# A change to a kernel

A Trainium2 kernel in Tile for eight cores. Each change is traced through the code before it is run; then its result is given, and at the end why.

## The inputs

From the reference program:

~~~python
kernel_name = 'mk_xattn_ffn_d1_seqx_r8_1ece05'
~~~

The reference program's inputs, by name, type and shape, before any split over the cores:

~~~text
x: bfloat16 [16, 256, 128]
ctx_768: bfloat16 [16, 64, 96]
L0_xattn_Wq: bfloat16 [128, 128]
L0_xattn_bq: bfloat16 [128]
L0_xattn_Wk: bfloat16 [96, 128]
L0_xattn_bk: bfloat16 [128]
L0_xattn_Wv: bfloat16 [96, 128]
L0_xattn_bv: bfloat16 [128]
L0_xattn_Wo: bfloat16 [128, 128]
L0_xattn_bo: bfloat16 [128]
L0_ffn_gate_w: bfloat16 [64, 128]
L0_ffn_gate_bias: bfloat16 [64]
L0_ffn_eg_w: bfloat16 [64, 64, 128]
L0_ffn_eu_w: bfloat16 [64, 64, 128]
L0_ffn_ed_w: bfloat16 [64, 128, 64]
L0_ffn_sg_w: bfloat16 [128, 128]
L0_ffn_su_w: bfloat16 [128, 128]
L0_ffn_sd_w: bfloat16 [128, 128]
~~~

## The kernel

This version passes the check below.

~~~python
import contextlib
import ml_dtypes
import numpy as np
import concourse.bass as bass
from concourse import mybir
from concourse.libnrt import PhysicalAddress, get_dma_mask_from_physical, logical_to_physical_core_id
BF = mybir.dt.bfloat16
F32 = mybir.dt.float32
I32 = mybir.dt.int32
ACT = mybir.ActivationFunctionType
ALU = mybir.AluOpType
AX = mybir.AxisListType
ENG = mybir.EngineType
RG = [list(range(8))]
SHARD = ("core_a", "core_b", "hbm")
SCALE = 1.0 / float(np.sqrt(8.0))
NFIX = 8
NLATE = 32 - NFIX
POOL = (0, 1, 2, 3, 4)
CACT = (5, 6, 7)
NEX = 6
LIMIT = 60.0
SAFE = "the value is a sum of one-hot products with a table of valid offsets"
def input_shard_spec():
    return {
        "x": (SHARD, None, None),
        "ctx_768": (SHARD, None, None),
        "L0_ffn_eg_w": (SHARD, None, None),
        "L0_ffn_eu_w": (SHARD, None, None),
        "L0_ffn_ed_w": (SHARD, None, None),
    }
C_SEL, C_ONE, C_M4, C_IO, C_TL, C_TU, C_EC, C_H, C_END = 0, 256, 320, 324, 388, 452, 516, 518, 534
def _consts():
    c = np.zeros((128, C_END), np.float32)
    for r in range(4):
        for hh in range(4):
            pp, s2 = divmod(hh, 2)
            o = C_SEL + pp * 128 + s2 * 64
            c[32 * r + hh, o : o + 64] = -1.0
    for p in range(128):
        s2 = p // 64
        for pp in range(2):
            o = C_ONE + pp * 32 + pp * 16 + s2 * 8
            c[p, o : o + 8] = 1.0
        c[p, C_M4 + (p % 32) // 8] = 1.0
        c[p, C_H + p // 8] = 1.0
    c[:, C_IO : C_IO + 64] = np.arange(64)[None]
    e = np.arange(64)
    c[:64, C_TL : C_TL + 64] = e[None, :] < e[:, None]
    c[:64, C_TU : C_TU + 64] = e[:, None] < e[None, :]
    c[:64, C_EC] = 128 * e
    c[:, C_EC + 1] = 1.0
    return c.astype(ml_dtypes.bfloat16)
def bc(ap, dim, n):
    shape = list(ap.shape)
    shape[dim] = n
    return ap.broadcast_to(shape)
def kernel(tc, ins, outs):
    nc = tc.nc
    out = outs[0]
    const_d = nc.inline_tensor(_consts(), name="kconst")
    ident_d = nc.inline_tensor(np.eye(128).astype(ml_dtypes.bfloat16), name="kident")
    x, ctx = ins["x"], ins["ctx_768"]
    with tc.sbuf_pool(name="sb", bufs=1) as sb:
        nc.scalar.preload_act_table_set("natural_log_exp_and_others")
        xs = sb.tile([128, 2, 2, 128], BF, name="xs")
        gu_raw = sb.tile([128, 8, 128], BF, name="gu_raw")
        d_raw = sb.tile([128, 8, 64], BF, name="d_raw")
        ctx_s = sb.tile([128, 96], BF, name="ctx_s")
        cst = sb.tile([128, C_END], BF, name="cst")
        idt = sb.tile([128, 128], BF, name="idt")
        bqf = sb.tile([128, 1], F32, name="bqf")
        wq = sb.tile([128, 128], BF, name="wq")
        wk = sb.tile([96, 128], BF, name="wk")
        wv = sb.tile([96, 128], BF, name="wv")
        wo = sb.tile([128, 128], BF, name="wo")
        bqk = sb.tile([128, 2], BF, name="bqk")
        rows = sb.tile([1, 2, 128], BF, name="rows")
        sh_raw = sb.tile([128, 3, 128], BF, name="sh_raw")
        gw_raw = sb.tile([64, 128], BF, name="gw_raw")
        gb = sb.tile([128, 64], BF, name="gb")
        gbc = sb.tile([64, 1], BF, name="gbc")
        sp = nc.sync.dma_start
        sp(out=xs[:].rearrange("p b j h -> p b (j h)"), in_=x.rearrange("b (p j) h -> p b (j h)", j=2))
        sp(out=idt[:], in_=ident_d[:, :])
        sp(out=ctx_s[:], in_=ctx.rearrange("b s c -> (b s) c"))
        sp(out=wk[:], in_=ins["L0_xattn_Wk"][:, :])
        sp(out=wq[:], in_=ins["L0_xattn_Wq"][:, :])
        sp(out=gu_raw[0:64], in_=ins["L0_ffn_eg_w"].rearrange("e i h -> i e h"))
        sp(out=gu_raw[64:128], in_=ins["L0_ffn_eu_w"].rearrange("e i h -> i e h"))
        sp(out=wv[:], in_=ins["L0_xattn_Wv"][:, :])
        sp(out=d_raw[:], in_=ins["L0_ffn_ed_w"].rearrange("e h i -> h e i"))
        sp(out=wo[:], in_=ins["L0_xattn_Wo"][:, :])
        sp(out=rows[:, 1], in_=ins["L0_xattn_bo"].rearrange("(o p) -> o p", o=1))
        sp(out=gw_raw[:], in_=ins["L0_ffn_gate_w"][:, :])
        for i, n in enumerate(("sg", "su", "sd")):
            sp(out=sh_raw[:, i], in_=ins[f"L0_ffn_{n}_w"][:, :])
        po = nc.gpsimd.dma_start
        po(out=cst[:], in_=const_d[:, :])
        po(out=bqk[:, 1:2], in_=ins["L0_xattn_bk"].rearrange("(p o) -> p o", o=1))
        po(out=bqk[:, 0:1], in_=ins["L0_xattn_bq"].rearrange("(p o) -> p o", o=1))
        po(out=rows[:, 0], in_=ins["L0_xattn_bv"].rearrange("(o p) -> o p", o=1))
        po(out=gb[:], in_=bc(ins["L0_ffn_gate_bias"].rearrange("(o e) -> o e", o=1), 0, 128))
        po(out=gbc[:], in_=ins["L0_ffn_gate_bias"].rearrange("(p o) -> p o", o=1))
        ident = idt[:]
        eps = sb.tile([128, 1], F32, name="eps")
        nc.vector.memset(eps[:], 1e-5)
        zer = sb.tile([128, 512], BF, name="zer")
        nc.vector.memset(zer[:], 0.0)
        ones1 = sb.tile([1, 128], BF, name="ones1")
        nc.vector.memset(ones1[:], 1.0)
        vbd = sb.tile([128, 2, 8, 32], BF, name="vbd")
        nc.vector.memset(vbd[:], 0.0)
        combT = sb.tile([128, 512], BF, name="combT")
        nc.vector.memset(combT[64:128], 0.0)
        ex = sb.tile([128, NFIX, 2, 64], BF, name="ex")
        nc.vector.memset(ex[64:128], 0.0)
        exl = sb.tile([128, NEX, 2, 64], BF, name="exl")
        nc.vector.memset(exl[64:128], 0.0)
        prm2 = sb.tile([128, 48], BF, name="prm2")
        nc.vector.memset(prm2[64:128], 0.0)
        biasp = sb.tile([128, 64], F32, name="biasp")
        my_gu = sb.tile([128, 1024], BF, name="my_gu")
        my_d = sb.tile([128, 1024], BF, name="my_d")
        all_gu = sb.tile([128, 8, 1024], BF, name="all_gu")
        all_d = sb.tile([128, 8, 1024], BF, name="all_d")
        w_gu = sb.tile([128, NFIX, 2, 2, 64], BF, name="w_gu")
        w_gul = sb.tile([128, NLATE, 2, 2, 64], BF, name="w_gul")
        w_d = [sb.tile([128, 128], BF, name=f"w_d{j}") for j in range(NFIX)]
        w_dl = sb.tile([128, NLATE, 128], BF, name="w_dl")
        shT = sb.tile([128, 448], BF, name="shT")
        x2h = sb.tile([128, 512], BF, name="x2h")
        res = sb.tile([128, 512], BF, name="res")
        got = [sb.tile([128, 512], BF, name=f"got{r}") for r in range(1, 8)]
        cnt_i = sb.tile([1, 2], I32, name="cnt_i")
        late_i = sb.tile([1, 48], I32, name="late_i")
        rank = sb.tile([64, 1], F32, name="rank")
        agu = all_gu[:].rearrange("p r f -> p (r f)")
        ad = all_d[:].rearrange("p r f -> p (r f)")
        def gather_gu(w, off, j, s2):
            return nc.gpsimd.tensor_copy(w[:, j, :, s2], agu[:, bass.ds(off, 128)].rearrange("p (g i) -> p g i", g=2))
        def gather_d(w, off, j, s2):
            ps = slice(64 * s2, 64 * s2 + 64)
            return nc.gpsimd.tensor_copy((w[j][ps] if isinstance(w, list) else w[ps, j]), ad[ps, bass.ds(off, 128)])
        def fetch_d(w, off, j, s2):
            ps = slice(64 * s2, 64 * s2 + 64)
            return nc.sync.dma_start(out=(w[j][ps] if isinstance(w, list) else w[ps, j]), in_=ad[ps, bass.ds(off, 128)])
        with tc.psum_pool(name="px", bufs=1) as px, tc.sbuf_pool(name="sm", bufs=1) as sm, tc.manual_schedule(engines={ENG.PE, ENG.Activation, ENG.DVE, ENG.SP, ENG.Pool}):
            def ring(shape, dt, name):
                return px.tile(shape, dt, name=name, tag="s", bufs=4)
            def one(tag, shape, dt, name):
                return px.tile(shape, dt, name=name, tag=tag, bufs=1)
            V, A, T = nc.vector, nc.scalar, nc.tensor
            x2 = px.tile([128, 4, 128], F32, name="x2")
            x2f = x2[:].rearrange("p t h -> p (t h)")
            def half(b):
                return slice(256 * b, 256 * b + 256)
            def ln_tiles(n, name):
                return [sb.tile([128, n] + sfx, F32, name=k + name) for k, sfx in (("st", [6]), ("mv", [2]), ("rs", []))]
            def rstd(rs, mv):
                A.activation(rs[:], mv[:, :, 1], ACT.Ln, bias=eps[:])
                A.activation(rs[:], rs[:], ACT.Exp, scale=-0.5)
            def warm(tag, n, cols=512):
                junk = ring([128, 512], F32, "junk") if tag == "s" else one(tag, [128, 512], F32, "junk")
                for _ in range(n):
                    T.matmul(junk[:, 0:cols], zer[:, 0:128], zer[:, 0:cols], start=True, stop=True)
            xn = sb.tile([128, 4, 128], BF, name="xn")
            xT = sb.tile([128, 512], BF, name="xT")
            qT = sb.tile([128, 512], BF, name="qT")
            kT = sb.tile([128, 2, 64], BF, name="kT")
            cT = sb.tile([96, 2, 2, 64], BF, name="cT")
            kbd = sb.tile([128, 2, 4, 64], BF, name="kbd")
            ln1 = [ln_tiles(2, f"a{b}") for b in range(2)]
            xT_ps = [None, None]
            q_ps = [None, None]
            def stats(b):
                st, mv, _ = ln1[b]
                for j in range(2):
                    V.bn_stats(st[:, j], xs[:, b, j])
                for j in range(2):
                    V.bn_aggr(mv[:, j], st[:, j])
            def norm(b, j):
                _, mv, rs = ln1[b]
                V.tensor_scalar(xn[:, 2 * b + j], xs[:, b, j], mv[:, j, 0:1], rs[:, j : j + 1], ALU.subtract, ALU.mult)
            def x_T(b):
                xT_ps[b] = ring([128, 256], BF, "xT_ps")
                for j in range(2):
                    T.transpose(xT_ps[b][:, 128 * j : 128 * j + 128], xn[:, 2 * b + j], ident)
            def q_mm(b):
                q_ps[b] = ring([128, 256], F32, "q_ps")
                T.matmul(q_ps[b][:], wq[:], xT[:, half(b)], start=True, stop=True)
            def k_bd(b):
                (G if b else V).tensor_tensor(kbd[:, b], bc(kT[:, b].unsqueeze(1), 1, 4), bc(cst[:, C_M4 : C_M4 + 4].unsqueeze(2), 2, 64), ALU.mult)
            G = nc.gpsimd
            gbf = sb.tile([64, 1], F32, name="gbf")
            r_gt = sb.tile([64, 64], F32, name="r_gt")
            r_eq = sb.tile([64, 64], F32, name="r_eq")
            prm = sb.tile([64, 64], BF, name="prm")
            ix_i = sb.tile([1, 64], I32, name="ix_i")
            rk = sb.tile([64, 1], F32, name="rk")
            stack = contextlib.ExitStack()
            G.tensor_copy(bqf[:], bqk[:, 0:1])
            cc = stack.enter_context(tc.collective(replica_groups=RG, shared_outs=[all_gu[:], all_d[:]], sems=2))
            qk_m = sb.tile([128, 3], F32, name="qk_m")
            qk_b = sb.tile([128, 1], BF, name="qk_b")
            bnd = sb.tile([1, 1], F32, name="bnd")
            bnd_i = sb.tile([1, 1], I32, name="bnd_i")
            def amax(i, ap):
                V.tensor_reduce(qk_m[:, i : i + 1], ap, AX.X, ALU.max, apply_absolute_value=True)
            warm("moe", 6)
            stats(0)
            cT_ps = one("r", [96, 128], BF, "cT_ps")
            T.transpose(cT_ps[:], ctx_s[:], ident)
            rstd(*ln1[0][:0:-1])
            A.copy(cT[:], bc(cT_ps[:].rearrange("c (b s) -> c b s", b=2).unsqueeze(2), 2, 2))
            stats(1)
            rstd(*ln1[1][:0:-1])
            T.matmul(x2f, ident, xs[:].rearrange("p b j h -> p (b j h)"), start=True, stop=True, skip_group_check=True)
            k_ps = one("c", [128, 2, 64], F32, "k_ps")
            T.matmul(k_ps[:], wk[:], cT[:, :, 0], start=True, stop=True)
            A.activation(kT[:], k_ps[:], ACT.Identity, bias=bqk[:, 1:2])
            norm(0, 0)
            norm(0, 1)
            x_T(0)
            warm("moe", 1)
            norm(1, 0)
            V.tensor_copy(xT[:, half(0)], xT_ps[0][:])
            norm(1, 1)
            q_mm(0)
            x_T(1)
            A.activation(qT[:, half(0)], q_ps[0][:], ACT.Identity, bias=bqk[:, 0:1])
            k_bd(0)
            k_bd(1)
            G.tensor_copy(gbf[:], gbc[:])
            G.tensor_scalar(r_gt[:], gb[0:64], gbf[:], None, ALU.is_gt)
            G.tensor_scalar(r_eq[:], gb[0:64], gbf[:], None, ALU.is_equal)
            amax(2, kT[:].rearrange("p b s -> p (b s)"))
            V.tensor_copy(xT[:, half(1)], xT_ps[1][:])
            tp = one("moe", [128, 8, 128], BF, "tp")
            for e in range(8):
                T.transpose(tp[:, e], gu_raw[:, e], ident)
            q_mm(1)
            amax(0, qT[:, half(0)])
            V.tensor_scalar(qT[:, half(1)], q_ps[1][:], bqf[:], None, ALU.add)
            V.tensor_copy(my_gu[:], tp[:].rearrange("p e f -> p (e f)"))
            amax(1, qT[:, half(1)])
            V.scalar_tensor_tensor(qk_b[:], qk_m[:, 0:1], qk_m[:, 1:2], qk_m[:, 2:3], ALU.max, ALU.mult)
            pT = sb.tile([128, 2, 4, 2, 256], BF, name="pT")
            def scores_T(b, r, m=None):
                rr = slice(32 * r, 32 * r + 32)
                e_ps = ring([128, 2, 256], F32, "e_ps")
                for pp in range(2):
                    T.matmul(e_ps[:, pp], kbd[rr, b, 2 * pp : 2 * pp + 2].rearrange("p h k -> p (h k)"), qT[rr, half(b)], start=True, stop=m is None, tile_position=(32 * r, 0))
                    if m is not None:
                        T.matmul(e_ps[:, pp], cst[rr, C_SEL + 128 * pp : C_SEL + 128 * pp + 128], m[rr, half(b)], start=False, stop=True, tile_position=(32 * r, 0))
                A.activation(pT[:, b, r], e_ps[:], ACT.Exp, scale=SCALE)
            for r in range(3):
                scores_T(0, r)
            warm("r", 2)
            scores_T(0, 3)
            scores_T(1, 0)
            v_ps = one("c", [128, 2, 128], F32, "v_ps")
            for b in range(2):
                T.matmul(v_ps[:, b], cT[:, b].rearrange("c u s -> c (u s)"), wv[:], start=True, stop=False)
                T.matmul(v_ps[:, b], ones1[:], rows[:, 0], start=False, stop=True)
            cc.remote_dma_broadcast_einops(all_gu[:], my_gu[:], remote_sem=cc.sems[0], repeat="R p f -> S p R f")
            G.tensor_tensor(r_eq[:], r_eq[:], cst[0:64, C_TL : C_TL + 64], ALU.mult)
            G.tensor_tensor(r_eq[:], r_eq[:], r_gt[:], ALU.add)
            G.tensor_scalar(biasp[:], gb[:], 0.5, None, ALU.add)
            scores_T(1, 1)
            bd_ps = one("r", [1, 16], F32, "bd_ps")
            T.matmul(bd_ps[:, 0:16], qk_b[:], cst[:, C_H : C_H + 16], start=True, stop=True)
            def v_bd(b):
                vv = v_ps[:, b].rearrange("k (r q d) -> k r q d", r=4, q=4)
                vb = vbd[:, b].rearrange("k p c -> k (p c)").rearrange("k (r z) -> k r z", r=4)
                for s2 in range(2):
                    ps = slice(64 * s2, 64 * s2 + 64)
                    for pp in range(2):
                        o = pp * 48 + s2 * 8
                        V.tensor_copy(vb[ps, :, o : o + 8], vv[ps, :, 2 * pp + s2])
            scores_T(1, 2)
            scores_T(1, 3)
            tp2 = one("moe", [128, 8, 128], BF, "tp2")
            for e in range(8):
                for s2 in range(2):
                    T.transpose(tp2[64 * s2 : 64 * s2 + 64, e], d_raw[:, e], ident)
            v_bd(0)
            V.tensor_reduce(bnd[:], bd_ps[:, 0:16], AX.X, ALU.max)
            V.tensor_scalar(bnd_i[:], bnd[:], LIMIT / SCALE, None, ALU.is_gt)
            v_bd(1)
            sT_ps = one("r", [128, 448], BF, "sT_ps")
            for i in range(3):
                T.transpose(sT_ps[:, 128 * i : 128 * i + 128], sh_raw[:, i], ident)
            T.transpose(sT_ps[:, 384:448], gw_raw[:], idt[0:64, 0:64])
            _, (big,) = nc.values_load_multi_w_load_instructions(bnd_i[0:1, 0:1], min_val=0, max_val=1, skip_runtime_bounds_check_because=SAFE)
            with tc.If(big > 0):
                m_sb = sb.tile([128, 4, 4, 32], BF, name="m_sb")
                mT = sb.tile([128, 512], BF, name="mT")
                V.memset(m_sb[:], 0.0)
                for b in range(2):
                    for r in range(4):
                        rr = slice(32 * r, 32 * r + 32)
                        s_ps = ring([128, 2, 256], F32, "s_ps")
                        for j in range(2):
                            t = 2 * b + j
                            T.matmul(s_ps[:, j], qT[rr, 128 * t : 128 * t + 128], kbd[rr, b].rearrange("p h k -> p (h k)"), start=True, stop=True, tile_position=(32 * r, 0))
                        V.tensor_reduce(m_sb[:, 2 * b : 2 * b + 2, r, 0:4], s_ps[:].rearrange("p j (h k) -> p j h k", h=4), AX.X, ALU.max)
                    mT_ps = ring([128, 256], BF, "mT_ps")
                    for j in range(2):
                        T.transpose(mT_ps[:, 128 * j : 128 * j + 128], m_sb[:, 2 * b + j].rearrange("p r c -> p (r c)"), ident)
                    A.copy(mT[:, half(b)], mT_ps[:])
                    for r in range(4):
                        scores_T(b, r, mT)
            at = sb.tile([128, 512], BF, name="at")
            rd = sb.tile([128, 512], F32, name="rd")
            xn2 = sb.tile([128, 4, 128], BF, name="xn2")
            ln2 = [ln_tiles(2, f"b{b}") for b in range(2)]
            hold = {}
            def attend_mm(b):
                den_ps = ring([128, 256], F32, "den_ps")
                for pp in range(2):
                    for r in range(4):
                        T.matmul(den_ps[32 * r : 32 * r + 32], cst[:, C_ONE + 32 * pp : C_ONE + 32 * pp + 32], pT[:, b, r, pp], start=(pp == 0), stop=(pp == 1), tile_position=(0, 32 * r))
                return den_ps
            def attend_v(b):
                od_ps = one("c" if b == 0 else "moe", [128, 256], F32, "od_ps")
                for pp in range(2):
                    for r in range(4):
                        T.matmul(od_ps[32 * r : 32 * r + 32], vbd[:, b, 2 * r + pp], pT[:, b, r, pp], start=(pp == 0), stop=(pp == 1), tile_position=(0, 32 * r))
                return od_ps
            def attend_ln(b, den_ps):
                A.activation(rd[:, half(b)], den_ps[:], ACT.Ln)
            def attend_rd(b):
                A.activation(rd[:, half(b)], rd[:, half(b)], ACT.Exp, scale=-1.0)
            def attend(b, od_ps):
                V.tensor_tensor(at[:, half(b)], od_ps[:], rd[:, half(b)], ALU.mult)
            def x2_add(b):
                for t in (2 * b, 2 * b + 1):
                    T.matmul(x2[:, t], at[:, 128 * t : 128 * t + 128], wo[:], start=False, stop=True, skip_group_check=True)
            def ln2_stats(b):
                st, mv, rs = ln2[b]
                for j in range(2):
                    V.bn_stats(st[:, j], x2[:, 2 * b + j])
                for j in range(2):
                    V.bn_aggr(mv[:, j], st[:, j])
                rstd(rs, mv)
            def xn2_op(b, j):
                _, mv, rs = ln2[b]
                V.tensor_scalar(xn2[:, 2 * b + j], x2[:, 2 * b + j], mv[:, j, 0:1], rs[:, j : j + 1], ALU.subtract, ALU.mult)
            with stack:
                V.tensor_reduce(rank[:], r_eq[:], AX.X, ALU.add)
                V.tensor_scalar(prm[:], cst[0:64, C_IO : C_IO + 64], rank[:], None, ALU.is_equal)
                V.tensor_copy(my_d[:], tp2[:].rearrange("p e f -> p (e f)"))
                V.tensor_scalar(rk[:], rank[:], float(2 * NFIX), None, ALU.is_ge)
                A.copy(shT[:], sT_ps[:])
                den = [attend_mm(b) for b in range(2)]
                od = [attend_v(0)]
                od.append(attend_v(1))
                ix_ps = one("r", [1, 64], F32, "ix_ps")
                T.matmul(ix_ps[:], cst[0:64, C_EC : C_EC + 1], prm[:], start=True, stop=True)
                for b in range(2):
                    attend_ln(b, den[b])
                for b in range(2):
                    attend_rd(b)
                attend(0, od[0])
                for t in range(4):
                    T.matmul(x2[:, t], ones1[:], rows[:, 1], start=False, stop=True, skip_group_check=True)
                warm("s", 1)
                x2_add(0)
                attend(1, od[1])
                V.tensor_copy(ix_i[:], ix_ps[:])
                x2_add(1)
                ln2_stats(0)
                ln2_stats(1)
                xn2_op(0, 0)
                xn2_op(0, 1)
                xn2_op(1, 0)
                A.preload_act_table_set("silu_and_others")
                warm("c", 4)
                cc.remote_dma_broadcast_einops(all_d[:], my_d[:], remote_sem=cc.sems[1], repeat="R p f -> S p R f")
                nc.gpsimd.tensor_copy(ex[0:64], bc(prm[:, 0 : 2 * NFIX].rearrange("p (j s) -> p j s", s=2).unsqueeze(3), 3, 64))
                cc.wait_inc(cc.sems[0], 16, acquire=[all_gu[:]])
                cc.wait_inc(cc.sems[1], 16, acquire=[all_d[:]])
            th = sb.tile([128, 4, 64], F32, name="th")
            sc = sb.tile([128, 4, 64], F32, name="sc")
            gm = sb.tile([128, 4, 8], F32, name="gm")
            g8 = sb.tile([128, 4, 8], F32, name="g8")
            gk = sb.tile([128, 4, 8], F32, name="gk")
            ms = sb.tile([128, 4, 64], F32, name="ms")
            t8 = sb.tile([128, 4, 8], F32, name="t8")
            ssum = sb.tile([128, 4], F32, name="ssum")
            rsum = sb.tile([128, 4], F32, name="rsum")
            sel = sb.tile([128, 4, 64], F32, name="sel")
            comb = sb.tile([128, 4, 64], BF, name="comb")
            x2T = [None, None]
            def bt(b):
                return slice(2 * b, 2 * b + 2)
            def to_h(b):
                x2T[b] = ring([128, 256], BF, "x2T_ps")
                for j in range(2):
                    T.transpose(x2T[b][:, 128 * j : 128 * j + 128], xn2[:, 2 * b + j], ident)
            def logits(b):
                V.tensor_copy(x2h[:, half(b)], x2T[b][:])
                lg = one("c" if b == 0 else "moe", [128, 2, 64], F32, "lg")
                for j in range(2):
                    t = 2 * b + j
                    T.matmul(lg[:, j], x2h[:, 128 * t : 128 * t + 128], shT[:, 384:448], start=True, stop=True)
                A.activation(th[:, bt(b)], lg[:], ACT.Tanh, scale=0.5)
            def r_sc(b):
                V.scalar_tensor_tensor(sc[:, bt(b)], th[:, bt(b)], 0.5, bc(biasp[:].unsqueeze(1), 1, 2), ALU.mult, ALU.add)
            def r_gm(b):
                V.tensor_reduce(gm[:, bt(b)], sc[:, bt(b)].rearrange("p t (g e) -> p t g e", g=8), AX.X, ALU.max)
            def r_g8(b):
                for t in (2 * b, 2 * b + 1):
                    V.max(g8[:, t], gm[:, t])
            def r_gk(b):
                V.tensor_tensor(gk[:, bt(b)], gm[:, bt(b)], bc(g8[:, bt(b), 3:4], 2, 8), ALU.is_ge)
            def r_ms(b):
                V.tensor_tensor(ms[:, bt(b)].rearrange("p t (g e) -> p (t g) e", g=8), sc[:, bt(b)].rearrange("p t (g e) -> p (t g) e", g=8), bc(gk[:, bt(b)].rearrange("p t g -> p (t g)").unsqueeze(2), 2, 8), ALU.mult)
            def r_t8(b):
                for t in (2 * b, 2 * b + 1):
                    V.max(t8[:, t], ms[:, t])
            def r_sum(b):
                V.tensor_reduce(ssum[:, bt(b)], t8[:, bt(b), 0:6], AX.X, ALU.add)
            def r_sel(b):
                for t in (2 * b, 2 * b + 1):
                    V.scalar_tensor_tensor(sel[:, t], ms[:, t], t8[:, t, 5:6], ms[:, t], ALU.is_ge, ALU.mult)
            def r_eps(b):
                V.tensor_scalar(ssum[:, bt(b)], ssum[:, bt(b)], 1e-8, None, ALU.add)
            def r_rec(b):
                V.reciprocal(rsum[:, bt(b)], ssum[:, bt(b)])
            def r_comb(b):
                for t in (2 * b, 2 * b + 1):
                    V.tensor_scalar(comb[:, t], sel[:, t], rsum[:, t : t + 1], None, ALU.mult)
            def r_combT(b):
                cbT_ps = one("moe" if b else "r", [64, 256], BF, "cbT_ps")
                for j in range(2):
                    T.transpose(cbT_ps[:, 128 * j : 128 * j + 128], comb[:, 2 * b + j], ident)
                V.tensor_copy(combT[0:64, half(b)], cbT_ps[:])
            s_sb = [sm.tile([128, 512], BF, name=f"s_sb{i}") for i in range(NFIX + 2)]
            u_sb = [sm.tile([128, 512], BF, name=f"u_sb{i}") for i in range(NFIX + 1)]
            su_sb = [sm.tile([128, 512], BF, name=f"su_sb{i}") for i in range(NFIX)]
            c_sb = [sm.tile([128, 512], BF, name=f"c_sb{i}") for i in range(3)]
            cu_sb = [sm.tile([128, 512], BF, name=f"cu_sb{i}") for i in range(4)]
            h_sb = [sm.tile([128, 512], BF, name=f"h_sb{i}") for i in range(5)]
            h_sh = sm.tile([128, 512], BF, name="h_sh")
            g_t, u_t, c_t = {}, {}, {}
            def wgu(w, j, g):
                return w[:, j, g].rearrange("p s i -> p (s i)")
            def s_of(j):
                return s_sb[NFIX if j < 0 else j][:]
            def gu_mm(j, t, g):
                t[j] = ring([128, 512], F32, "gu_ps")
                T.matmul(t[j][:], shT[:, 128 * g : 128 * g + 128] if j < 0 else wgu(w_gu, j, g), x2h[:], start=True, stop=True)
            def g_mm(j):
                gu_mm(j, g_t, 0)
            def u_mm(j):
                gu_mm(j, u_t, 1)
            def silu(j):
                A.activation(s_of(j), g_t[j][:], ACT.Silu)
            def pre(j):
                g_mm(j)
                u_mm(j)
                evac(j)
            def evac(j):
                silu(j)
                A.copy(u_sb[j if j >= 0 else NFIX][:], u_t[j][:])
                if j in POOL:
                    nc.gpsimd.tensor_tensor(su_sb[j][:], u_sb[j][:], s_of(j), ALU.mult)
            def cmb(j):
                c_t[j] = ring([128, 512], F32, "c_ps") if j in CACT else one(("c", "moe", "c", "moe", "r")[j], [128, 512], F32, "c_ps")
                T.matmul(c_t[j][:], ex[:, j].rearrange("p s f -> p (s f)"), combT[:], start=True, stop=True)
                if j in CACT:
                    A.copy(c_sb[(j + 1) % 3][:], c_t[j][:])
            def hid(j):
                V.tensor_tensor(h_sb[j % 5][:], (c_sb[(j + 1) % 3] if j in CACT else c_t[j])[:], su_sb[j][:], ALU.mult)
            def gate(j):
                V.tensor_tensor(su_sb[j][:], u_sb[j][:], s_of(j), ALU.mult)
            def down(j):
                for t in range(4):
                    h = (h_sh if j < 0 else h_sb[j % 5])[:, 128 * t : 128 * t + 128]
                    T.matmul(x2[:, t], h, shT[:, 256:384] if j < 0 else w_d[j][:], start=False, stop=True, skip_group_check=True)
            _, offs_po = nc.values_load_multi_w_load_instructions(ix_i[0:1, 0 : 2 * NFIX], engines=[ENG.Pool], min_val=0, max_val=63 * 128, skip_runtime_bounds_check_because=SAFE)
            for s in range(2 * NFIX):
                gather_gu(w_gu, offs_po[s], s // 2, s % 2)
            _, offs_sp = nc.values_load_multi_w_load_instructions(ix_i[0:1, 0 : 2 * NFIX], engines=[ENG.SP], min_val=0, max_val=63 * 128, skip_runtime_bounds_check_because=SAFE)
            for j in range(NFIX):
                fetch_d(w_d, offs_sp[2 * j], j, 0)
            for j in range(6, NFIX):
                fetch_d(w_d, offs_sp[2 * j + 1], j, 1)
            to_h(0)
            xn2_op(1, 1)
            to_h(1)
            logits(0)
            logits(1)
            r_sc(0)
            r_gm(0)
            pre(-1)
            r_g8(0)
            r_sc(1)
            r_gk(0)
            r_gm(1)
            r_ms(0)
            r_g8(1)
            pre(0)
            r_t8(0)
            r_gk(1)
            r_sum(0)
            r_ms(1)
            r_sel(0)
            r_eps(0)
            r_t8(1)
            r_rec(0)
            pre(1)
            for j in range(3):
                gather_d(w_d, offs_po[2 * j + 1], j, 1)
            pre(2)
            r_sum(1)
            r_comb(0)
            r_sel(1)
            r_eps(1)
            r_rec(1)
            pre(3)
            r_combT(0)
            r_comb(1)
            pre(4)
            for j in range(3, 6):
                gather_d(w_d, offs_po[2 * j + 1], j, 1)
            r_combT(1)
            lt = one("r", [64, 64], F32, "lt")
            act_f = sb.tile([64, 1], F32, name="act_f")
            act_b = sb.tile([64, 1], BF, name="act_b")
            pos = sb.tile([64, 1], F32, name="pos")
            for t in range(4):
                T.matmul(lt[:, 0:1], comb[:, t], cst[:, C_EC + 1 : C_EC + 2], start=(t == 0), stop=(t == 3))
            g_mm(5)
            cmb(0)
            cmb(1)
            u_mm(5)
            evac(5)
            V.scalar_tensor_tensor(act_f[:], lt[:, 0:1], 0.0, rk[:], ALU.is_gt, ALU.mult)
            V.tensor_copy(act_b[:], act_f[:])
            V.tensor_tensor(h_sh[:], u_sb[NFIX][:], s_of(-1), ALU.mult)
            lp = one("r", [64, 64], F32, "lp")
            T.matmul(lp[:, 0:1], cst[0:64, C_TU : C_TU + 64], act_b[:], start=True, stop=True)
            hid(0)
            pre(6)
            cmb(2)
            hid(1)
            V.tensor_copy(pos[:], lp[:, 0:1])
            V.tensor_scalar(prm2[0:64], cst[0:64, C_IO : C_IO + 48], pos[:], act_f[:], ALU.is_equal, ALU.mult)
            pre(7)
            cmb(3)
            hid(2)
            li = one("r", [1, 64], F32, "li")
            T.matmul(li[:, 0:48], cst[0:64, C_EC : C_EC + 1], prm2[0:64], start=True, stop=True)
            T.matmul(li[:, 48:49], act_b[:], cst[0:64, C_EC + 1 : C_EC + 2], start=True, stop=True)
            cmb(5)
            gate(5)
            V.tensor_scalar(cnt_i[:, 0:1], li[:, 48:49], 1.0, None, ALU.max)
            V.tensor_copy(late_i[:], li[:, 0:48])
            down(-1)
            cmb(6)
            cmb(4)
            A.copy(exl[0:64], bc(prm2[0:64, 0 : 2 * NEX].rearrange("p (j s) -> p j s", s=2).unsqueeze(3), 3, 64))
            down(0)
            cmb(7)
            for j in range(3, NFIX):
                if j + 1 == NFIX:
                    _, (n,) = nc.values_load_multi_w_load_instructions(cnt_i[0:1, 0:1], min_val=1, max_val=48, skip_runtime_bounds_check_because=SAFE)
                if j < NFIX - 2:
                    down(j - 2)
                hid(j)
                if j < 5:
                    gate(j + 3)
            gp, up, cp = [None] * 2, [None] * 2, [None] * 2
            for i in range(2):
                gp[i], up[i] = ring([128, 512], F32, "g_l"), ring([128, 512], F32, "u_l")
                cp[i] = one("moe" if i else "c", [128, 512], F32, "c_l")
            sl = s_sb[NFIX:] + s_sb[:2]
            s_w, s_wd, s_pe, s_pc, s_a, s_cu, s_h, s_x2, s_done, s_hp = (tc.alloc_semaphore(n) for n in ("s_w", "s_wd", "s_pe", "s_pc", "s_a", "s_cu", "s_h", "s_x2", "s_done", "s_hp"))
            s_d = [tc.alloc_semaphore(f"s_d{i}") for i in range(8)]
            fin = [t[:] for t in (w_dl, w_gul, *w_d[4:], x2h, combT, all_gu, all_d, prm2, exl, x2, res, *h_sb, late_i, *gp, *up, *cp, *sl, *c_sb[:2], *cu_sb)]
            with tc.tile_critical(name="late", done={(s_done, 1): fin}):
                regs = {}
                def late_down(k, ts=range(4), sem=None, count=None):
                    nc.tensor.wait_ge(s_wd, k + 1)
                    nc.tensor.wait_ge(s_d[k % 8], 16 * (k // 8 + 1))
                    nc.tensor.wait_ge(sem or s_h, count or k + 1)
                    for t in ts:
                        m = nc.tensor.matmul(x2[:, t], h_sb[(NFIX + k) % 5][:, 128 * t : 128 * t + 128], w_dl[:, k], start=False, stop=True, skip_group_check=True)
                    return m
                def item_down(k):
                    late_down(k) if k >= 0 else down(NFIX + k)
                def late_h(k, parts=1, eng=nc.vector, sem=s_h):
                    eng.wait_ge(s_a, 2 * k + 2)
                    for i in range(parts):
                        eng.wait_ge(s_cu, k + 1 + (i if eng is nc.vector else 0))
                        cols = slice(512 // parts * i, 512 // parts * (i + 1))
                        eng.tensor_tensor(h_sb[(NFIX + k) % 5][:, cols], sl[k % 4][:, cols], cu_sb[k % 4][:, cols], ALU.mult).then_inc(sem, 1)
                def late_c(k):
                    c = cp[k % 2]
                    if k >= 2:
                        nc.tensor.wait_ge(s_a, 2 * k - 3)
                    if k < NEX:
                        m = nc.tensor.matmul(c[:], exl[:, k].rearrange("p s f -> p (s f)"), combT[:], start=True, stop=True)
                    else:
                        for s2 in range(2):
                            m = nc.tensor.matmul(c[64 * s2 : 64 * s2 + 64], bc(prm2[:, 2 * k + s2 : 2 * k + s2 + 1], 1, 64), combT[:], start=True, stop=True, tile_position=(0, 64 * s2))
                    m.then_inc(s_pc, 1)
                def late_pair(k):
                    b = k % 2
                    if k % 8 == 0:
                        for eng in (ENG.Pool, ENG.SP):
                            _, v = nc.values_load_multi_w_load_instructions(late_i[0:1, 2 * k : 2 * k + 16], engines=[eng], min_val=0, max_val=63 * 128, skip_runtime_bounds_check_because=SAFE)
                            regs.update({(eng, 2 * k + i): v[i] for i in range(16)})
                    if k % 2 == 0:
                        for i in (k, k + 1):
                            gather_gu(w_gul, regs[ENG.Pool, 2 * i], i, 0)
                            gather_gu(w_gul, regs[ENG.Pool, 2 * i + 1], i, 1).then_inc(s_w, 1)
                        nc.gpsimd.wait_ge(s_w, k + 2)
                        for i in (k, k + 1):
                            gather_d(w_dl, regs[ENG.Pool, 2 * i + 1], i, 1).then_inc(s_wd, 1)
                        nc.gpsimd.wait_ge(s_wd, k + 2)
                    if k >= 8:
                        nc.sync.wait_ge(s_pe, 2 * (k - 4) + 1)
                    fetch_d(w_dl, regs[ENG.SP, 2 * k], k, 0).then_inc(s_d[k % 8], 16)
                    if k == 0:
                        late_c(0)
                    nc.tensor.wait_ge(s_w, k + 1)
                    if k >= 2:
                        nc.tensor.wait_ge(s_a, 2 * k - 2)
                    nc.tensor.matmul(gp[b][:], wgu(w_gul, k, 0), x2h[:], start=True, stop=True).then_inc(s_pe, 1)
                    if k >= 2:
                        nc.tensor.wait_ge(s_cu, k - 1)
                    nc.tensor.matmul(up[b][:], wgu(w_gul, k, 1), x2h[:], start=True, stop=True).then_inc(s_pe, 1)
                    if k + 1 < NLATE:
                        late_c(k + 1)
                    item_down(k - 4)
                    nc.scalar.wait_ge(s_pc, k + 1)
                    if k >= 2:
                        nc.scalar.wait_ge(s_cu, k - 1)
                    nc.scalar.copy(c_sb[b][:], cp[b][:]).then_inc(s_a, 1)
                    nc.scalar.wait_ge(s_pe, 2 * k + 1)
                    if k >= 4:
                        nc.scalar.wait_ge(s_h, k - 3)
                    nc.scalar.activation(sl[k % 4][:], gp[b][:], ACT.Silu).then_inc(s_a, 1)
                def late_cu(k, parts=1):
                    nc.vector.wait_ge(s_a, 2 * k + 1)
                    nc.vector.wait_ge(s_pe, 2 * k + 2)
                    if k >= 4:
                        nc.vector.wait_ge(s_h, k - 3)
                    for i in range(parts):
                        cols = slice(512 // parts * i, 512 // parts * (i + 1))
                        nc.vector.tensor_tensor(cu_sb[k % 4][:, cols], up[k % 2][:, cols], c_sb[k % 2][:, cols], ALU.mult).then_inc(s_cu, 1)
                def last_down(k):
                    late_cu(k, 2)
                    if k:
                        late_h(k - 1, 2, eng=nc.gpsimd, sem=s_hp)
                    late_h(k, 2)
                    for i in (3, 2):
                        item_down(k - i)
                    if not k:
                        item_down(-1)
                    for i in range(2):
                        if k:
                            late_down(k - 1, (2 * i, 2 * i + 1), s_hp, i + 1)
                        m = late_down(k, (2 * i, 2 * i + 1), count=max(k, 1) + i)
                    m.then_inc(s_x2, 1)
                    nc.vector.wait_ge(s_x2, 1)
                    nc.vector.tensor_copy(res[:], x2f).then_inc(s_done, 1)
                def late(k):
                    late_pair(k)
                    if k + 1 == NLATE:
                        return last_down(k)
                    with nc.If(n <= 2 * (k + 1)):
                        last_down(k)
                    with nc.Else():
                        late_cu(k)
                        if k:
                            late_h(k - 1)
                        late(k + 1)
                    for eng in (nc.gpsimd, nc.tensor, nc.scalar, nc.vector, nc.sync):
                        eng.nop(nofuse=True)
                late(0)
            with tc.collective(replica_groups=RG, shared_outs=[t[:] for t in got], sems=7) as cc:
                for arm in tc.SwitchCoreId([ENG.Pool, ENG.SP, ENG.Activation]):
                    rank0 = arm.logical - arm.logical % 8
                    r = arm.logical - rank0
                    def mask(a, b):
                        return get_dma_mask_from_physical(*(logical_to_physical_core_id(rank0 + k, arm.node_id_4) for k in (a, b)))
                    if r:
                        pa = PhysicalAddress.from_phys(logical_to_physical_core_id(rank0, arm.node_id_4), node_id=arm.node_id_4)
                        cc.remote_dma(got[r - 1][:], res[:], remote_sem=cc.sems[r - 1], pid=pa.pnc, routing_id=pa.rid, dma_engine_mask=mask(r, 0))
                    else:
                        cc.wait_entry_barrier(synchronizes=[got[0][:]])
                        for k, eng in zip((0, 1, 4, 5, 2, 3, 6, 7), (nc.sync, nc.sync, nc.scalar, nc.scalar, nc.sync, nc.scalar, nc.sync, nc.scalar)):
                            if k:
                                cc.wait_inc(cc.sems[k - 1], mask(k, 0).bit_count(), acquire=[got[k - 1][:]])
                            eng.dma_start(
                                out=out[2 * k : 2 * k + 2].rearrange("b (p j) h -> p b (j h)", j=2),
                                in_=(got[k - 1] if k else res)[:].rearrange("p (b f) -> p b f", b=2))
~~~

## The check

Each version is built for the chip and then run in the instruction-level simulator with its race detector on. The run must end, and the outputs must be finite and agree with the reference within bounds. A version can fail by a data race, a semaphore race, a deadlock, NaN or inf, wrong values, a read of memory that it has not written, or a refusal by the build. The simulator fills memory that was never written with NaN and refuses most reads of bytes that still belong to an earlier tile. Tile gives a tile its slot at its first write; tiles of one tag take their slots in the order in which the code first writes them, while other ready work may be reordered; a deadlock over slots is found when the kernel is built.

## Change 1, to the kernel above

~~~diff
--- before.py
+++ after.py
@@ -151,8 +151,9 @@
             def one(tag, shape, dt, name):
                 return px.tile(shape, dt, name=name, tag=tag, bufs=1)
             V, A, T = nc.vector, nc.scalar, nc.tensor
-            x2 = px.tile([128, 4, 128], F32, name="x2")
-            x2f = x2[:].rearrange("p t h -> p (t h)")
+            x2s = [px.tile([128, 512], F32, name=f"x2_{i}") for i in range(2)]
+            def x2(t):
+                return x2s[t // 2][:, t % 2 * 128 : t % 2 * 128 + 128]
             def half(b):
                 return slice(256 * b, 256 * b + 256)
             def ln_tiles(n, name):
@@ -209,13 +210,16 @@
                 V.tensor_reduce(qk_m[:, i : i + 1], ap, AX.X, ALU.max, apply_absolute_value=True)
             warm("moe", 6)
             stats(0)
-            cT_ps = one("r", [96, 128], BF, "cT_ps")
+            cT_ps = one("moe", [96, 128], BF, "cT_ps")
             T.transpose(cT_ps[:], ctx_s[:], ident)
             rstd(*ln1[0][:0:-1])
             A.copy(cT[:], bc(cT_ps[:].rearrange("c (b s) -> c b s", b=2).unsqueeze(2), 2, 2))
             stats(1)
             rstd(*ln1[1][:0:-1])
-            T.matmul(x2f, ident, xs[:].rearrange("p b j h -> p (b j h)"), start=True, stop=True, skip_group_check=True)
+            def x2_init(i):
+                T.matmul(x2s[i][:, 256:512], zer[:, 0:128], zer[:, 0:256], start=True, stop=True, skip_group_check=True)
+                T.matmul(x2s[i][:, 0:256], ident, xs[:].rearrange("p b j h -> p (b j h)")[:, half(i)], start=True, stop=True, skip_group_check=True)
+            x2_init(1)
             k_ps = one("c", [128, 2, 64], F32, "k_ps")
             T.matmul(k_ps[:], wk[:], cT[:, :, 0], start=True, stop=True)
             A.activation(kT[:], k_ps[:], ACT.Identity, bias=bqk[:, 1:2])
@@ -256,7 +260,7 @@
                 A.activation(pT[:, b, r], e_ps[:], ACT.Exp, scale=SCALE)
             for r in range(3):
                 scores_T(0, r)
-            warm("r", 2)
+            warm("c", 2)
             scores_T(0, 3)
             scores_T(1, 0)
             v_ps = one("c", [128, 2, 128], F32, "v_ps")
@@ -268,8 +272,8 @@
             G.tensor_tensor(r_eq[:], r_eq[:], r_gt[:], ALU.add)
             G.tensor_scalar(biasp[:], gb[:], 0.5, None, ALU.add)
             scores_T(1, 1)
-            bd_ps = one("r", [1, 16], F32, "bd_ps")
-            T.matmul(bd_ps[:, 0:16], qk_b[:], cst[:, C_H : C_H + 16], start=True, stop=True)
+            bd_ps = x2s[1][0:1, 480:496]
+            T.matmul(bd_ps, qk_b[:], cst[:, C_H : C_H + 16], start=False, stop=True, skip_group_check=True)
             def v_bd(b):
                 vv = v_ps[:, b].rearrange("k (r q d) -> k r q d", r=4, q=4)
                 vb = vbd[:, b].rearrange("k p c -> k (p c)").rearrange("k (r z) -> k r z", r=4)
@@ -285,13 +289,14 @@
                 for s2 in range(2):
                     T.transpose(tp2[64 * s2 : 64 * s2 + 64, e], d_raw[:, e], ident)
             v_bd(0)
-            V.tensor_reduce(bnd[:], bd_ps[:, 0:16], AX.X, ALU.max)
+            V.tensor_reduce(bnd[:], bd_ps, AX.X, ALU.max)
             V.tensor_scalar(bnd_i[:], bnd[:], LIMIT / SCALE, None, ALU.is_gt)
             v_bd(1)
-            sT_ps = one("r", [128, 448], BF, "sT_ps")
+            sT_ps = x2s[0][:, 256:480].bitcast(BF)
             for i in range(3):
                 T.transpose(sT_ps[:, 128 * i : 128 * i + 128], sh_raw[:, i], ident)
             T.transpose(sT_ps[:, 384:448], gw_raw[:], idt[0:64, 0:64])
+            T.matmul(x2s[0][:, 0:256], ident, xs[:].rearrange("p b j h -> p (b j h)")[:, half(0)], start=True, stop=True, skip_group_check=True)
             _, (big,) = nc.values_load_multi_w_load_instructions(bnd_i[0:1, 0:1], min_val=0, max_val=1, skip_runtime_bounds_check_because=SAFE)
             with tc.If(big > 0):
                 m_sb = sb.tile([128, 4, 4, 32], BF, name="m_sb")
@@ -336,39 +341,39 @@
                 V.tensor_tensor(at[:, half(b)], od_ps[:], rd[:, half(b)], ALU.mult)
             def x2_add(b):
                 for t in (2 * b, 2 * b + 1):
-                    T.matmul(x2[:, t], at[:, 128 * t : 128 * t + 128], wo[:], start=False, stop=True, skip_group_check=True)
+                    T.matmul(x2(t), at[:, 128 * t : 128 * t + 128], wo[:], start=False, stop=True, skip_group_check=True)
             def ln2_stats(b):
                 st, mv, rs = ln2[b]
                 for j in range(2):
-                    V.bn_stats(st[:, j], x2[:, 2 * b + j])
+                    V.bn_stats(st[:, j], x2(2 * b + j))
                 for j in range(2):
                     V.bn_aggr(mv[:, j], st[:, j])
                 rstd(rs, mv)
             def xn2_op(b, j):
                 _, mv, rs = ln2[b]
-                V.tensor_scalar(xn2[:, 2 * b + j], x2[:, 2 * b + j], mv[:, j, 0:1], rs[:, j : j + 1], ALU.subtract, ALU.mult)
+                V.tensor_scalar(xn2[:, 2 * b + j], x2(2 * b + j), mv[:, j, 0:1], rs[:, j : j + 1], ALU.subtract, ALU.mult)
             with stack:
                 V.tensor_reduce(rank[:], r_eq[:], AX.X, ALU.add)
                 V.tensor_scalar(prm[:], cst[0:64, C_IO : C_IO + 64], rank[:], None, ALU.is_equal)
                 V.tensor_copy(my_d[:], tp2[:].rearrange("p e f -> p (e f)"))
                 V.tensor_scalar(rk[:], rank[:], float(2 * NFIX), None, ALU.is_ge)
-                A.copy(shT[:], sT_ps[:])
+                A.copy(shT[:], sT_ps)
                 den = [attend_mm(b) for b in range(2)]
                 od = [attend_v(0)]
                 od.append(attend_v(1))
-                ix_ps = one("r", [1, 64], F32, "ix_ps")
-                T.matmul(ix_ps[:], cst[0:64, C_EC : C_EC + 1], prm[:], start=True, stop=True)
+                ix_ps = x2s[1][0:1, 256:320]
+                T.matmul(ix_ps, cst[0:64, C_EC : C_EC + 1], prm[:], start=False, stop=True, skip_group_check=True)
                 for b in range(2):
                     attend_ln(b, den[b])
                 for b in range(2):
                     attend_rd(b)
                 attend(0, od[0])
                 for t in range(4):
-                    T.matmul(x2[:, t], ones1[:], rows[:, 1], start=False, stop=True, skip_group_check=True)
+                    T.matmul(x2(t), ones1[:], rows[:, 1], start=False, stop=True, skip_group_check=True)
                 warm("s", 1)
                 x2_add(0)
                 attend(1, od[1])
-                V.tensor_copy(ix_i[:], ix_ps[:])
+                V.tensor_copy(ix_i[:], ix_ps)
                 x2_add(1)
                 ln2_stats(0)
                 ln2_stats(1)
@@ -433,7 +438,7 @@
                 for t in (2 * b, 2 * b + 1):
                     V.tensor_scalar(comb[:, t], sel[:, t], rsum[:, t : t + 1], None, ALU.mult)
             def r_combT(b):
-                cbT_ps = one("moe" if b else "r", [64, 256], BF, "cbT_ps")
+                cbT_ps = one("moe" if b else "c", [64, 256], BF, "cbT_ps")
                 for j in range(2):
                     T.transpose(cbT_ps[:, 128 * j : 128 * j + 128], comb[:, 2 * b + j], ident)
                 V.tensor_copy(combT[0:64, half(b)], cbT_ps[:])
@@ -468,7 +473,7 @@
                 if j in POOL:
                     nc.gpsimd.tensor_tensor(su_sb[j][:], u_sb[j][:], s_of(j), ALU.mult)
             def cmb(j):
-                c_t[j] = ring([128, 512], F32, "c_ps") if j in CACT else one(("c", "moe", "c", "moe", "r")[j], [128, 512], F32, "c_ps")
+                c_t[j] = ring([128, 512], F32, "c_ps") if j in CACT else one(("c", "moe", "c", "moe", "c")[j], [128, 512], F32, "c_ps")
                 T.matmul(c_t[j][:], ex[:, j].rearrange("p s f -> p (s f)"), combT[:], start=True, stop=True)
                 if j in CACT:
                     A.copy(c_sb[(j + 1) % 3][:], c_t[j][:])
@@ -479,7 +484,7 @@
             def down(j):
                 for t in range(4):
                     h = (h_sh if j < 0 else h_sb[j % 5])[:, 128 * t : 128 * t + 128]
-                    T.matmul(x2[:, t], h, shT[:, 256:384] if j < 0 else w_d[j][:], start=False, stop=True, skip_group_check=True)
+                    T.matmul(x2(t), h, shT[:, 256:384] if j < 0 else w_d[j][:], start=False, stop=True, skip_group_check=True)
             _, offs_po = nc.values_load_multi_w_load_instructions(ix_i[0:1, 0 : 2 * NFIX], engines=[ENG.Pool], min_val=0, max_val=63 * 128, skip_runtime_bounds_check_because=SAFE)
             for s in range(2 * NFIX):
                 gather_gu(w_gu, offs_po[s], s // 2, s % 2)
@@ -527,12 +532,12 @@
             for j in range(3, 6):
                 gather_d(w_d, offs_po[2 * j + 1], j, 1)
             r_combT(1)
-            lt = one("r", [64, 64], F32, "lt")
+            lt = x2s[1][0:64, 448:512]
             act_f = sb.tile([64, 1], F32, name="act_f")
             act_b = sb.tile([64, 1], BF, name="act_b")
             pos = sb.tile([64, 1], F32, name="pos")
             for t in range(4):
-                T.matmul(lt[:, 0:1], comb[:, t], cst[:, C_EC + 1 : C_EC + 2], start=(t == 0), stop=(t == 3))
+                T.matmul(lt[:, 0:1], comb[:, t], cst[:, C_EC + 1 : C_EC + 2], start=False, stop=(t == 3), skip_group_check=True)
             g_mm(5)
             cmb(0)
             cmb(1)
@@ -541,8 +546,8 @@
             V.scalar_tensor_tensor(act_f[:], lt[:, 0:1], 0.0, rk[:], ALU.is_gt, ALU.mult)
             V.tensor_copy(act_b[:], act_f[:])
             V.tensor_tensor(h_sh[:], u_sb[NFIX][:], s_of(-1), ALU.mult)
-            lp = one("r", [64, 64], F32, "lp")
-            T.matmul(lp[:, 0:1], cst[0:64, C_TU : C_TU + 64], act_b[:], start=True, stop=True)
+            lp = x2s[1][0:64, 384:448]
+            T.matmul(lp[:, 0:1], cst[0:64, C_TU : C_TU + 64], act_b[:], start=False, stop=True, skip_group_check=True)
             hid(0)
             pre(6)
             cmb(2)
@@ -552,9 +557,9 @@
             pre(7)
             cmb(3)
             hid(2)
-            li = one("r", [1, 64], F32, "li")
-            T.matmul(li[:, 0:48], cst[0:64, C_EC : C_EC + 1], prm2[0:64], start=True, stop=True)
-            T.matmul(li[:, 48:49], act_b[:], cst[0:64, C_EC + 1 : C_EC + 2], start=True, stop=True)
+            li = x2s[1][0:1, 320:384]
+            T.matmul(li[:, 0:48], cst[0:64, C_EC : C_EC + 1], prm2[0:64], start=False, stop=True, skip_group_check=True)
+            T.matmul(li[:, 48:49], act_b[:], cst[0:64, C_EC + 1 : C_EC + 2], start=False, stop=True, skip_group_check=True)
             cmb(5)
             gate(5)
             V.tensor_scalar(cnt_i[:, 0:1], li[:, 48:49], 1.0, None, ALU.max)
@@ -580,15 +585,15 @@
             sl = s_sb[NFIX:] + s_sb[:2]
             s_w, s_wd, s_pe, s_pc, s_a, s_cu, s_h, s_x2, s_done, s_hp = (tc.alloc_semaphore(n) for n in ("s_w", "s_wd", "s_pe", "s_pc", "s_a", "s_cu", "s_h", "s_x2", "s_done", "s_hp"))
             s_d = [tc.alloc_semaphore(f"s_d{i}") for i in range(8)]
-            fin = [t[:] for t in (w_dl, w_gul, *w_d[4:], x2h, combT, all_gu, all_d, prm2, exl, x2, res, *h_sb, late_i, *gp, *up, *cp, *sl, *c_sb[:2], *cu_sb)]
-            with tc.tile_critical(name="late", done={(s_done, 1): fin}):
+            fin = [t[:] for t in (w_dl, w_gul, *w_d[4:], x2h, combT, all_gu, all_d, prm2, exl, *x2s, res, *h_sb, late_i, *gp, *up, *cp, *sl, *c_sb[:2], *cu_sb)]
+            with tc.tile_critical(name="late", done={(s_done, 2): fin}):
                 regs = {}
                 def late_down(k, ts=range(4), sem=None, count=None):
                     nc.tensor.wait_ge(s_wd, k + 1)
                     nc.tensor.wait_ge(s_d[k % 8], 16 * (k // 8 + 1))
                     nc.tensor.wait_ge(sem or s_h, count or k + 1)
                     for t in ts:
-                        m = nc.tensor.matmul(x2[:, t], h_sb[(NFIX + k) % 5][:, 128 * t : 128 * t + 128], w_dl[:, k], start=False, stop=True, skip_group_check=True)
+                        m = nc.tensor.matmul(x2(t), h_sb[(NFIX + k) % 5][:, 128 * t : 128 * t + 128], w_dl[:, k], start=False, stop=True, skip_group_check=True)
                     return m
                 def item_down(k):
                     late_down(k) if k >= 0 else down(NFIX + k)
@@ -665,10 +670,11 @@
                     for i in range(2):
                         if k:
                             late_down(k - 1, (2 * i, 2 * i + 1), s_hp, i + 1)
-                        m = late_down(k, (2 * i, 2 * i + 1), count=max(k, 1) + i)
-                    m.then_inc(s_x2, 1)
+                        late_down(k, (2 * i, 2 * i + 1), count=max(k, 1) + i).then_inc(s_x2, 1)
                     nc.vector.wait_ge(s_x2, 1)
-                    nc.vector.tensor_copy(res[:], x2f).then_inc(s_done, 1)
+                    nc.vector.tensor_copy(res[:, half(0)], x2s[0][:, 0:256]).then_inc(s_done, 1)
+                    nc.scalar.wait_ge(s_x2, 2)
+                    nc.scalar.copy(res[:, half(1)], x2s[1][:, 0:256]).then_inc(s_done, 1)
                 def late(k):
                     late_pair(k)
                     if k + 1 == NLATE:
~~~

### Trace

1. Hunks in order.
 - `x2` becomes `x2s`, two [128,512] F32 tiles, with the function `x2(t)`.
 - `cT_ps` moves from tag r to moe. `x2_init` is defined and only `x2_init(1)` runs.
 - `warm("r", 2)` becomes tag c.
 - `bd_ps` becomes `x2s[1][0:1, 480:496]`, start=False.
 - `sT_ps` becomes `x2s[0][:, 256:480].bitcast(BF)`, followed by an identity matmul into `x2s[0][:, 0:256]`.
 - `x2_add`, `ln2_stats`, `xn2_op` and `down` use `x2(t)`. `ix_ps` becomes `x2s[1][0:1, 256:320]`.
 - `cbT_ps` for b=0 and `cmb(4)` move from r to c.
 - `lt`, `lp`, `li` become columns 448:512, 384:448, 320:384 of `x2s[1]`.
 - `fin` lists `*x2s`; the done count becomes 2.
 - `last_down` increments `s_x2` twice; DVE and ACT each copy half of `res`.

2. PSUM space. Tag s takes 4 banks, moe 1, c 1, and `x2_0` and `x2_1` one each (512×4 = 2048 bytes). The sum is 8 of 8. Any surviving r tile would make nine. Its former users were `cT_ps`, the warm, `bd_ps`, `sT_ps`, `ix_ps`, `cbT_ps`, `cmb(4)`, `lt`, `lp` and `li`; each is altered, so eight it is.

3. Names. `x2f` was used by the initial matmul and the final copy; both are rewritten. Subscripted `x2[:, t]` was in `x2_add`, the bias loop, `ln2_stats`, `xn2_op`, `down` and `late_down`, and bare `x2` in `fin`; all are changed. `x2(3)` gives tile 1, columns 128:256; `x2(0)` gives tile 0, columns 0:128. Distinct names keep the two tiles apart, as with `w_d{j}`.

4. Is `x2s[0]` initialised although `x2_init(0)` never runs? The four transposes write BF columns 0:448, which are words 256:480. Then `T.matmul(x2s[0][:, 0:256], ident, ...[:, half(0)], start=True` writes 0:256 on all 128 partitions. Words 480:512 are neither written nor read. The later start=False adds for t=0,1 land where bits are set. Every word that is read has its writer.

5. Does that start=True destroy `sT_ps` before `A.copy(shT[:], sT_ps)`? The Trainium skill's page "PSUM — Partial Sum Buffer" says first_mm clears bits over the bank, not data; bytes not written keep their values. Transposes write pairs of 2-byte slots at word-aligned even runs (128, 128, 128, 64), so each element lands in place. The copy reads good data. The first bias matmul on `x2(0)` is a write to the same bank after that ACT read, and Tile orders the two engines.

6. Bits in `x2s[1]`. `x2_init(1)` first writes zeros to 256:512 and sets those bits, then a start=True on 0:256 clears the whole bank and sets only 0:256. So 256:512 holds zero with clear bits. Bits are kept per quadrant × column, so each later start=False user must have fresh columns.
 - `bd_ps`: 480:496.
 - `ix_ps`: 256:320.
 - `lt`: only column 448.
 - `lp`: only column 384.
 - `li`: 320:368 and 368.

 All are disjoint. `lt` runs t=0 as overwrite and t=1..3 as accumulation, giving the sum wanted. The others are written once. No start=True reaches this bank after the init, so residual columns 0:256 keep accumulating.

7. Bank conflicts outside the critical section. DVE reads `bd_ps`, `ix_ps`, `lt`, `lp`, `li` from a bank that PE also writes. All are views of one tile, and Tile serialises two engines on a bank within a tensor. Among the waits this adds: `x2_add(1)` waits for the `ix_i` copy; the `lp` matmul waits for `act_f`; `down(-1)` waits for `late_i`. Could one close a cycle? DVE reaches `late_i` after `gate(5)` and `hid(2)`, which need `evac(5)`, `cmb(2)` and Pool's product, all issued before `down(-1)`. No cycle appears.

8. Slots of tag c. The order is `k_ps`, warm, `v_ps`, `od[0]`, warm, `lg` 0, `cbT_ps` 0, `c_t[0]`, `c_t[2]`, `c_t[4]`, `cp[0]`. The second warm waits for `attend(0)`. `cbT_ps` waits for the tanh of `lg` 0; `cmb(0)` waits for the `combT` copy in `r_combT(0)`. `cmb(2)` waits for `hid(0)`, written earlier. `cmb(4)` waits for `hid(2)`, written before `li`. `cp[0]` waits for `hid(4)`, in the loop ahead of the critical section. For moe: warm, `cT_ps`, warm, `tp`; the second warm waits for the `cT` copy, which ACT issues earlier. Each predecessor's reader precedes its successor's writer.

9. The tail in `last_down`. For i=0 PE issues t=0,1 of item k-1 (if k) and of item k, then increments `s_x2` to 1; for i=1, t=2,3, to 2. Can DVE read `x2s[0]` too early? All `item_down` matmuls on t=0,1 precede on the PE queue, and the TensorE page says matmuls start and complete in program order, so 1 implies tile 0 is final. PE then writes only `x2s[1]`, a different bank. ACT waits for 2, after which PE writes neither. At k=0 the same two increments occur; at k=23 `last_down` is reached without an If, with the same counts.

10. Semaphores. `s_x2` is raised by PE alone, in order. `s_done` is raised once by DVE and once by ACT; the completion value 2 needs both, so their mutual order does not matter. Only one runtime branch calls `last_down`. Both waits on `s_x2` precede their `s_done` increments, so completion at 2 covers them.

11. Legality and `res`. DVE writes `res` columns 0:256, ACT 256:512, disjoint bytes. ACT reads fp32 PSUM and writes BF to SBUF, allowed; copy is in every table set. `late_down` returns its matmul, so `.then_inc` has an instruction. `remote_dma` and the output DMA read `res` after the critical section, covered by `fin`. Matmul outputs stay fp32 within one bank; only transposes write BF.

12. Weighing. No certain fault and no schedule-dependent one was found. The riskiest new access is the scratch use of `x2s[1][:, 256:512]` with start=False, closed by `x2_init(1)`'s second start=True matmul and disjoint columns. Next is the split drain, closed by in-order matmul completion and `(s_done, 2)`. The remaining doubt is a builder check on the bitcast view, on which the Trainium skill does not say. The forecast is a pass.

Verdict before the run: it passes the check (chance of passing: 86 in 100).

### Result

The version passed the check.

## Why change 1 passed

A near version deadlocked:

~~~text
concourse.bass_interp.DeadlockException: Deadlock detected!
Tile li_841 (needed by I-842, InstMatmult from kernel.py::558) is waiting for a slot of tag 'moe' of pool 'px' (bufs=1); all of that tag's slots are held by c_ps_838.
If the tiles on a line above must be live at the same time, raise bufs= for their tag or give some of them another tag.
Core 0, ins I-843, InstMatmult from kernel.py::559 deadlocked waiting for instruction I-842, InstMatmult from kernel.py::558 to start in instruction I-843
Core 0, ins I-845, InstMatmult from kernel.py::474 deadlocked waiting for instruction I-843, InstMatmult from kernel.py::559 to start in instruction I-845
[cut]
~~~

From that version to this one (the hunks that bear on the fault; 6 others are left out):

~~~diff
--- before.py
+++ after.py
@@ -555,7 +558,7 @@
             cmb(3)
             hid(2)
-            li = one("moe", [1, 64], F32, "li")
-            T.matmul(li[:, 0:48], cst[0:64, C_EC : C_EC + 1], prm2[0:64], start=True, stop=True)
-            T.matmul(li[:, 48:49], act_b[:], cst[0:64, C_EC + 1 : C_EC + 2], start=True, stop=True)
+            li = x2s[1][0:1, 320:384]
+            T.matmul(li[:, 0:48], cst[0:64, C_EC : C_EC + 1], prm2[0:64], start=False, stop=True, skip_group_check=True)
+            T.matmul(li[:, 48:49], act_b[:], cst[0:64, C_EC + 1 : C_EC + 2], start=False, stop=True, skip_group_check=True)
             cmb(5)
             gate(5)
~~~

The riskiest place was the routing scratch, which lost tag r.

In the near version `li = one("moe", [1, 64], F32, "li")` follows `cmb(3)`, and moe has one buffer. By the order of the code, `c_ps_838` is the tile of `cmb(3)`, the last `c_ps` written before `li`, and its only reader is `hid(3)` in the later loop. On DVE, `hid(3)` stands behind `V.tensor_scalar(cnt_i[:, 0:1], li[:, 48:49], ...)`, which needs `li`. So the first `li` matmul, I-842, waits for a slot that `hid(3)` must free, and `hid(3)` waits for `li`. The message shows the slot wait and the PE instructions queued behind it; the DVE half comes from the code.

Here `li = x2s[1][0:1, 320:384]` takes no slot, so that wait is gone.

Its matmuls use `start=False`. By the Trainium skill's PSUM page, a start clears the bits of the whole bank in the quadrants it writes, and would break the running sums in 0:256. `x2_init(1)` leaves 256:512 zero with clear bits, and columns 320:368 and 368 are used by nothing else.

The rule, from the message and the code: a one-buffer slot is freed only by its holder's last access, which must not queue behind a reader of the waiting tile.

The trace in hindsight. The forecast was right. Steps 6 to 8 decided it: step 6 keeps the scratch columns disjoint under `start=False`, step 7 follows the new waits around `late_i`, and step 8 walks the tags. Recounted: 4+1+1+2 = 8 banks; 448 BF columns are 224 words, 256:480; `s_x2` reaches 1, then 2; `s_done` reaches 2.

One detail of step 7 is off: it lists the wait of the `lp` matmul for `act_f` as added, but that matmul already reads `act_b`, which is copied from `act_f`, so the wait is not new.

Step 12's open doubt about the bitcast view is settled for the builder and simulator by the pass. A chip run is not shown. Step 8 gives only the head of moe's order; the near version's deadlock sat in its tail, after `cmb(3)`.

To carry over. When scratch tiles are moved onto a shared one-buffer PSUM tag, find the last reader of the tile before each one and check that it does not queue behind a reader of the new tile. When they move into spare columns of an accumulating bank instead, check that no start flag and no 1- or 2-byte transpose reaches that bank in the quadrants of its sums once its sums have begun, that the columns are disjoint, and that their bits are clear or their data zero at first use.
